# A change to a kernel

A Trainium2 kernel in raw Bass. Each change is traced through the code before it is run; then its result is given, and at the end why.

## The inputs

From the reference program:

~~~python
kernel_name = 'mk_cond_seq_d2_seqx_r4_d025d2'
~~~

The reference program's inputs, by name, type and shape:

~~~text
x: float32 [32, 256, 256]
itok_B_34_63: int32 [32]
fside_Bx16xSxS_0: float32 [32, 16, 256, 256]
condB_safetyscore: float32 [32]
mask_Bx1xSxS_bk0: bool [32, 1, 256, 256]
L0_cond_W_ada: float32 [256, 512]
L0_cond_b_ada: float32 [512]
L0_cond_Wq: float32 [256, 256]
L0_cond_bq: float32 [256]
L0_cond_Wk: float32 [256, 256]
L0_cond_bk: float32 [256]
L0_cond_Wv: float32 [256, 256]
L0_cond_bv: float32 [256]
L0_cond_Wo: float32 [256, 256]
L0_cond_bo: float32 [256]
L0_cond_W1: float32 [256, 1024]
L0_cond_b1: float32 [1024]
L0_cond_W2: float32 [1024, 256]
L0_cond_b2: float32 [256]
L0_cond_g2: float32 [256]
L0_cond_beta2: float32 [256]
L1_cond_U: float32 [256, 32]
L1_cond_V: float32 [256, 32]
L1_cond_safety_bias: float32 [256]
L1_cond_gate_w1: float32 [64, 256]
L1_cond_gate_b1: float32 [64]
L1_cond_gate_w2: float32 [1, 64]
L1_cond_gate_b2: float32 [1]
L1_cond_resp_w: float32 [256, 32]
L1_cond_resp_b: float32 [256]
~~~

## The kernel

This version passes the check below. Parts that the changes do not touch are left out, as marked.

~~~python
from contextlib import ExitStack
import numpy as np
import concourse.bass as bass
from concourse import mybir
F32 = mybir.dt.float32
F32R = mybir.dt.float32r
BF16 = mybir.dt.bfloat16
I32 = mybir.dt.int32
U8 = mybir.dt.uint8
ALU = mybir.AluOpType
ACT = mybir.ActivationFunctionType
P = 128
B, S, D = 32, 256, 256
H, HD = 16, 16
F = 1024
R = 32
GW = 64
QT = S // P
DC = D // P
FC = F // P
# ... lines 21 to 36 left out
HI_LO = [(0, 0), (0, 1), (1, 0)]
U_ACT = [0, 2]
def u_done(owner_has, b, j):
    return 2 * b.n + sum(1 for k in range(j + 1) if (k in U_ACT) == owner_has)
def f32(a):
    return a.bitcast(F32)
class Batch:
    def __init__(self, off, i=None):
        self.par = off % 2
        self.half = off // 2 if i is None else i + off // 2
        self.n = off if i is None else 2 * i + off
        self.off, self.i = off, i
    def plus(self, k):
        return Batch(self.off + k, self.i)
# ... lines 51 to 54 left out
def run_batches(eng, first, loop_from, loop_to, last, body):
    for b in range(first, loop_from):
        body(Batch(b), b)
    with eng.Fori(0, (loop_to - loop_from) // 2) as i:
        for off in range(2):
            body(Batch(loop_from + off, i), None)
    for b in range(loop_to, last):
        body(Batch(b), b)
def attention_block_kernel(nc, x, itok, fside, score, mask, W_ada, b_ada, Wq, bq, Wk, bk, Wv, bv, Wo, bo,
                           W1, b1, W2, b2, g2, beta2, U, V, safety_bias, gate_w1T, gate_b1, gate_w2T, gate_b2,
                           resp_wT, resp_b, freqs, out):
    with ExitStack() as ctx:
        def sb(name, shape, dt=F32):
            return ctx.enter_context(nc.sbuf_tensor(name, shape, dt))
        def sem(name):
            return ctx.enter_context(nc.semaphore(name))
# ... lines 71 to 76 left out
        ident = sb("ident", [P, P]); later = sb("later", [P, R, R]); expo = sb("expo", [P, 2, 2])
# ... lines 78 to 82 left out
        gw1 = sb("gw1", [P, DC, GW]); gb1 = sb("gb1", [P, GW]); gw2 = sb("gw2", [P, GW]); gb2 = sb("gb2", [P, 1]); gb2h = sb("gb2h", [P, 1])
# ... lines 84 to 102 left out
        pv_sb = sb("pv_sb", [P, 2, NG, S]); rec = sb("rec", [P, QT, H]); ctxn = sb("ctxn", [P, QT, D]); ctxT = sb("ctxT", [P, DC, S]); x2s = sb("x2s", [P, 2, QT, D])
# ... lines 104 to 107 left out
        w2s = [lay("w2_high", [P, FC, D], w2s_at), lay("w2_rest", [P, FC, D], w2s_at + 4 * FC * D)]
        gTs_at = w2s_at + 4 * 2 * FC * D
        gTs = [lay("gT_high", [P, 2, FC, S], gTs_at), lay("gT_rest", [P, 2, FC, S], gTs_at + 4 * 2 * FC * S)]
        hT_parts = lay("hT_parts", [P, 2, 2, DC, S], vt_at)
        hTs = [hT_parts[:, :, k] for k in range(2)]
        hidTs = [lay("hidT_high", [P, DC, S], xt_at), lay("hidT_rest", [P, DC, S], xt_at + 4 * DC * S)]
        us = [lay("u_high", [P, DC, P], xres_at), lay("u_rest", [P, DC, P], xres_at + 4 * DC * P)]
        ts, zs = lay("t_parts", [P, D], xres_at + 4 * 2 * DC * P), lay("z_parts", [P, S], xres_at + 4 * (2 * DC * P + D))
# ... lines 116 to 125 left out
        th = carve(4, 2, S)
        hid = carve(2, QT, D)
        y2 = carve(2, QT, D)
        yb = carve(2, QT, D)
        yn = carve(QT, D)
        hT = carve(DC, S)
        up = carve(4, 2, S)
        gT = carve(FC, S)
        hidT = carve(DC, S)
        rsp = carve(QT, D)
        fin = carve(2, QT, D)
        pooled = sb("pooled", [P, DC]); h1 = sb("h1", [P, GW]); h1w = sb("h1w", [P, GW]); zsum = sb("zsum", [P, 1]); gth = sb("gth", [P, 1]); strg = sb("strg", [P, 2])
        st6b = sb("st6b", [P, QT, 6]); mvb = sb("mvb", [P, 2, QT, 2]); vpeb = sb("vpeb", [P, QT]); rstdb = sb("rstdb", [P, QT]); mnegb = sb("mnegb", [P, QT]); nmrb = sb("nmrb", [P, QT])
        bank = [ctx.enter_context(nc.psum_tensor(f"bank{i}", [P, 512], F32)) for i in range(8)]
        def tiles2(i):
            return bank[i][:].rearrange("p (a s) -> p a s", a=2)
        score_ps = [tiles2(r) for r in range(HG)]
# ... lines 143 to 148 stand in the diff
        s_act0 = sem("s_act0"); s_adaps = sem("s_adaps");
        s_gcol = sem("s_gcol"); s_gram = sem("s_gram"); s_gii = sem("s_gii"); s_gnrm = sem("s_gnrm"); s_gp = sem("s_gp"); s_grec = sem("s_grec"); s_gcoef = sem("s_gcoef"); s_gprod = sem("s_gprod"); s_gupd = sem("s_gupd"); s_gself = sem("s_gself")
        s_rm = sem("s_rm"); s_rmc = sem("s_rmc")
        s_x = [sem("s_x0"), sem("s_x1")]; s_mk = [sem("s_mk0"), sem("s_mk1")]; s_bias = [sem(f"s_bias{i}") for i in range(RING)]
        s_x2st = [sem("s_x2st0"), sem("s_x2st1")]
        s_maskv = sem("s_maskv"); s_masked = sem("s_masked"); s_pool = sem("s_pool"); s_rstd = sem("s_rstd")
        s_stats6 = sem("s_stats6"); s_stats = sem("s_stats"); s_reduced = sem("s_reduced"); s_ptd = sem("s_ptd"); s_xT = sem("s_xT")
        s_qev = sem("s_qev"); s_kev = sem("s_kev"); s_v = sem("s_v"); s_xres = sem("s_xres"); s_rec = sem("s_rec"); s_ctxn = sem("s_ctxn"); s_x2 = sem("s_x2")
        s_xn = sem("s_xn"); s_exp = sem("s_exp"); s_pta = sem("s_pta"); s_pvc = sem("s_pvc"); s_ctxT = sem("s_ctxT")
        s_qk = sem("s_qk"); s_tp = sem("s_tp"); s_pv = sem("s_pv"); s_xtp = sem("s_xtp"); s_qp = sem("s_qp"); s_kp = sem("s_kp"); s_vp = sem("s_vp"); s_xb = sem("s_xb")
        s_cn = sem("s_cn"); s_cT = sem("s_cT"); s_o = sem("s_o")
# ... lines 160 to 165 stand in the diff
            return w.rearrange("(c p) n -> p c n", p=P)
        def load_x01(sp, i):
            sp.dma_start(xt[:, i], x[i].rearrange("(t p) d -> p t d", p=P)).then_inc(s_x[i], 16)
        loads_t = [(tti[:], itok.partition_broadcast(P)), (frq[:], freqs.rearrange("(p a) -> p a", a=1)), (scr[:], score.partition_broadcast(P))]
        loads_ada = [(wada[:], columns(W_ada)), (bada[:], b_ada)]
        loads_att = [(wv[:], columns(Wv)), (bvb[:], bv.partition_broadcast(P)), (bob[:], bo.partition_broadcast(P)), (wo[:], columns(Wo)),
                     (uv[:, 0], columns(U)), (uv[:, 1], columns(V))]
        loads_rest = [(dst, src, s_load) for dst, src in [
            (w1[:], W1.rearrange("(c p) n -> p c n", p=P)), (w2[:], W2.rearrange("(c p) n -> p c n", p=P)),
            (b1c[:], b1), (g2c[:], g2), (be2c[:], beta2), (b2b[:], b2.partition_broadcast(P)),
            (cb[:], resp_b.partition_broadcast(P)), (cb2[:], safety_bias.partition_broadcast(P)),
            (gw1[:], gate_w1T.rearrange("(c p) n -> p c n", p=P)),
            (gb1[:], gate_b1.partition_broadcast(P)), (gw2[:], gate_w2T.rearrange("p a -> (p a)").partition_broadcast(P)), (gb2[:], gate_b2.partition_broadcast(P)),
# ... lines 179 to 190 left out
        def _(sp):
            for dst, src in loads_t:
                sp.dma_start(dst, src).then_inc(s_load_t, 16)
            load_x01(sp, 0)
            for dst, src in loads_ada:
                sp.dma_start(dst, src).then_inc(s_load_ada, 16)
            sp.dma_start(wq[:], columns(Wq)).then_inc(s_load_q, 16)
            sp.dma_start(wk[:], columns(Wk)).then_inc(s_load_k, 16)
            for t, src in enumerate((bq, bk)):
                sp.dma_start(bqr[:, t], src).then_inc(s_load_qkb, 16)
            def load_mask(b):
                sp.dma_start(mk[:, b.par], mask[bass.ds(b.n, 1)].rearrange("a c (t p) k -> p (a c t) k", p=P)).then_inc(s_mk[b.par], 16)
            def load_bias(b, c):
                slot = 2 * b.par + c
                for qt in range(QT):
                    sp.dma_start(ring[:, slot, qt], bias_chunk(b, c, qt)).then_inc(s_bias[slot], 16)
            def load_x(b):
                sp.wait_ge(s_xn, b.n - 1)
                sp.dma_start(xt[:, b.par], x_view(b)).then_inc(s_x[b.par], 16)
# ... lines 210 to 217 left out
            def store_x2(b):
                sp.wait_ge(s_x2, b.n + 1)
                sp.dma_start(x2_d[bass.ds(b.n, 1)].rearrange("a (t p) d -> p (a t) d", p=P), x2s[:, b.par]).then_inc(s_x2st[b.par], 16)
            def load_y(b):
                sp.wait_ge(s_x2st[b.par], 16 * b.half + 16)
                sp.dma_start(y2[:, b.par], x2_d[bass.ds(b.n, 1)].rearrange("a (t p) d -> p (a t) d", p=P)).then_inc(s_y[b.par], 16)
            def body(b, n):
                if n is None or n + 3 < B:
                    load_x(b.plus(3))
                if n == B - 3:
                    for dst, src, loaded in loads_rest:
                        sp.dma_start(dst, src).then_inc(loaded, 16)
                    load_y(Batch(0))
                    load_y(Batch(1))
                if n is None or 1 <= n < B - 1:
                    sp.wait_ge(s_tp, H * b.n)
# ... lines 234 to 236 left out
                if n is None or n + 2 < B:
                    sp.wait_ge(s_maskv, b.n + 1)
                    sp.nop(nofuse=True)
                    load_mask(b.plus(2))
                if n is None or n + 2 < B:
                    sp.wait_ge(s_tp, H * b.n + CH)
                    load_bias(b.plus(2), 0)
            run_batches(sp, 0, 3, B - 3, B, body)
            def store_out(b):
                sp.wait_ge(s2_fin, b.n + 1)
                sp.dma_start(out[bass.ds(b.n, 1)].rearrange("a (t p) d -> p (a t) d", p=P), fin[:, b.par]).then_inc(s_out[b.par], 16)
            store_x2(Batch(B - 2))
            def next_y(b):
                sp.wait_ge(s2_yn, b.n + 1)
                sp.wait_ge(s2_yb, b.n + 1)
                load_y(b.plus(2))
# ... lines 253 to 266 stand in the diff
            nc.gpsimd.memset(later[:], 1.0)
            nc.gpsimd.memset(expo[:, 0], -0.5)
            nc.gpsimd.memset(expo[:, 1], 0.5).then_inc(s_gp, 1)
            pool.wait_ge(s_gp, 1)
            nc.gpsimd.affine_select(out=ident[:], in_=ident[:], compare_op=ALU.not_equal, fill=1.0, base=0,
                                    pattern=[[-1, P]], channel_multiplier=1)
            nc.gpsimd.affine_select(out=later[:], in_=later[:], compare_op=ALU.is_gt, fill=0.0, base=0,
                                    pattern=[[-1, R], [1, R]], channel_multiplier=0).then_inc(s_const, 1)
            pool.wait_ge(s_const, 1)
            def gs_norm(i):
# ... lines 277 to 281 left out
                nc.gpsimd.tensor_scalar(nrme[:], nrm[:], GS_EPS, 1.0, ALU.add, ALU.mult).then_inc(s_gnrm, 1)
            def gs_update(i):
                pool.wait_ge(s_gcoef, i + 1)
                pool.nop(nofuse=True)
                for a in range(2):
                    for c in range(DC):
                        ins = nc.gpsimd.tensor_scalar(gprod[:, a, c], coef[:, a], qcol[:, a, c:c + 1], 1.0, ALU.mult, ALU.mult)
                ins.then_inc(s_gprod, 1)
                pool.wait_ge(s_gprod, i + 1)
                nc.gpsimd.tensor_tensor(uv[:], uv[:], gprod[:], ALU.add).then_inc(s_gupd, 1)
            def inv_std(b):
# ... lines 293 to 296 left out
                nc.gpsimd.tensor_scalar(vpe[:], mv[:, :, 1], LN_EPS, 1.0, ALU.add, ALU.mult)
                nc.gpsimd.tensor_scalar(mneg[:], mv[:, :, 0], -1.0, 1.0, ALU.mult, ALU.mult).then_inc(s_pool, 1)
# ... lines 299 to 301 left out
                nc.gpsimd.tensor_tensor(nmr[:], mneg[:], rstd[:], ALU.mult).then_inc(s_rstd, 1)
# ... lines 303 to 310 left out
            def mask_values(b):
# ... lines 312 to 315 left out
                nc.gpsimd.tensor_scalar(maskv[:], mk[:, b.par], MASKED, 1.0, ALU.mult, ALU.mult).then_inc(s_maskv, 1)
                pool.wait_ge(s_maskv, b.n + 1)
            def add_mask(b, g):
# ... lines 319 to 321 left out
                for qt in range(QT):
                    v = ring[:, slot, qt, h0:h0 + HG]
                    m = maskv[:, qt:qt + 1].to_broadcast([P, HG, S])
                    nc.gpsimd.tensor_tensor(v, v, m, ALU.add).then_inc(s_masked, 1)
            def inv_std2(b):
# ... lines 327 to 331 left out
                nc.gpsimd.tensor_scalar(mnegb[:], mvb[:, b.par, :, 0], -1.0, 1.0, ALU.mult, ALU.mult).then_inc(s2_pool, 1)
# ... lines 333 to 337 left out
                nc.gpsimd.tensor_tensor(nmrb[:], mnegb[:], rstdb[:], ALU.mult).then_inc(s2_rstd, 1)
            def add_b2(b):
                pool.wait_ge(s_y[b.par], 16 * b.half + 16)
                if b.i is not None or b.off >= 2:
                    pool.wait_ge(s2_hid, b.n - 1)
                nc.gpsimd.tensor_tensor(yb[:, b.par], y2[:, b.par], b2b[:].unsqueeze(1).to_broadcast([P, QT, D]), ALU.add).then_inc(s2_yb, 1)
# ... lines 344 to 372 left out
            def body2(b, n):
# ... lines 374 to 379 left out
        def _(dve):
# ... lines 381 to 402 left out
            nc.vector.tensor_scalar(turns[:, 0], ang[:], 1.0 / TWO_PI, None, ALU.mult)
            link(nc.vector.tensor_scalar(turns[:, 1], ang[:], 1.0 / TWO_PI, 0.25, ALU.mult, ALU.add))
            link(nc.vector.tensor_scalar(turns[:], turns[:], MAGIC, None, ALU.add))
            link(nc.vector.tensor_scalar(turns[:], turns[:], -MAGIC, None, ALU.add))
            link(nc.vector.scalar_tensor_tensor(red[:], turns[:], -C1, ang[:].unsqueeze(1).to_broadcast([P, 2, B]), ALU.mult, ALU.add))
            link(nc.vector.scalar_tensor_tensor(red2[:], turns[:], -C2, red[:], ALU.mult, ALU.add))
            link(nc.vector.scalar_tensor_tensor(red[:], turns[:], -C3, red2[:], ALU.mult, ALU.add))
            link(nc.vector.tensor_scalar(red[:, 1], red[:, 1], float(np.pi / 2), None, ALU.add))
# ... lines 411 to 414 left out
            for a in range(2):
                ins = nc.vector.tensor_copy(perm[:].rearrange("p (r a d) -> p a r d", r=HG, a=2)[:, a], ident[:].rearrange("p (d a r) -> p a r d", d=HD, a=2)[:, a])
# ... lines 417 to 427 left out
            for a in range(2):
                nc.vector.tensor_scalar(by_head[:, :, a], by_dim[:, :, a], HD ** -0.5, None, ALU.mult)
            dve.wait_ge(s_sin, 1)
            link(nc.vector.scalar_tensor_tensor(emb[:], sct[:], 1.0, sc[:], ALU.add, ALU.mult))
            nc.vector.tensor_scalar(emb[:], emb[:], 0.5, None, ALU.mult).then_inc(s_emb, 1)
            nc.vector.tensor_scalar(modh[:], modt[:], 0.25, 0.25, ALU.mult, ALU.add)
            dve.wait_ge(s_bqk, 1)
            perm_ps = bank[6][:, 0:2 * DC].rearrange("p (t c) -> p t c", t=2)
            nc.vector.tensor_scalar(bqk[:, 0], perm_ps[:, 0], HD ** -0.5, None, ALU.mult)
            link(nc.vector.tensor_copy(bqk[:, 1], perm_ps[:, 1]))
            for a in range(2):
                nc.vector.tensor_scalar(bqm[:, a], bqk[:, 0], half[:, a:a + 1], None, ALU.mult)
            by_dim, by_head = heads_in_rows(wk, wkp)
            dve.wait_ge(s_load_k, 16)
# ... lines 442 to 447 stand in the diff
                nc.vector.tensor_scalar(adaS[:, c], bank[5][:, c * B:(c + 1) * B], bada[:, c:c + 1], 1.0, ALU.add, ALU.add)
            for c in range(DC):
                link(nc.vector.tensor_scalar(adaB[:, c], bank[5][:, (DC + c) * B:(DC + c + 1) * B], bada[:, DC + c:DC + c + 1], None, ALU.add))
            def gs_products(b):
                i = b.n
                dve.wait_ge(s_gram, i + 1)
                if b.i is not None or b.off >= 1:
                    dve.wait_ge(s_gcoef, i)
                nc.vector.tensor_copy(gii[:], gs_ps[:, :, bass.ds(i, 1)].rearrange("p a r -> p (a r)"))
                ahead = later[:, bass.ds(i, 1)].to_broadcast([P, 2, R])
                nc.vector.scalar_tensor_tensor(gsb[:], gs_ps, -1.0, ahead, ALU.mult, ALU.mult).then_inc(s_gii, 1)
# ... lines 459 to 461 left out
            def response_matrix():
                dve.wait_ge(s_rm, 1)
                nc.vector.tensor_copy(gram[:], bank[4][0:R, 0:R].unsqueeze(1).to_broadcast([R, HG, R]))
                nc.vector.tensor_copy(t1[:], bank[4][0:R, D:2 * D]).then_inc(s_rmc, 1)
            def reduce_head(b, h):
# ... lines 467 to 469 left out
                for qt in range(QT):
# ... lines 471 to 474 left out
                    nc.vector.tensor_tensor_reduce(out=v, in0=score_ps[h % HG][:, qt], in1=v, scale=-1.0, scalar=ROW_MAX_NEG,
                                                   op0=ALU.add, op1=ALU.min, accum_out=nmax[:, b.par, h, qt:qt + 1]).then_inc(s_reduced, 1)
# ... lines 477 to 480 left out
            def xT_out(b):
                dve.wait_ge(s_xtp, b.n + 1)
                for c in range(DC):
                    ins = nc.vector.tensor_scalar(xT[:, c], prep_ps[:, c], adaS[:, c, bass.ds(b.n, 1)], adaB[:, c, bass.ds(b.n, 1)], ALU.mult, ALU.add)
# ... lines 485 to 492 left out
            def k_out(b):
                dve.wait_ge(s_kp, b.n + 1)
                nc.vector.tensor_tensor(kT[:, b.par], prep_ps, bqk[:, 1].unsqueeze(2).to_broadcast([P, DC, S]), ALU.add).then_inc(s_kev, 1)
# ... lines 496 to 501 left out
            def xres_out(b):
# ... lines 503 to 505 left out
                nc.vector.tensor_tensor(xres[:, b.par], prep_ps, bob[:].unsqueeze(1).to_broadcast([P, QT, D]), ALU.add).then_inc(s_xres, 1)
            def normalise_ctx(b, qt):
# ... lines 508 to 511 left out
                nc.vector.tensor_tensor(ctxn[:, qt].rearrange("p (h d) -> p h d", d=HD), heads[:, :, 0:HD],
                                        rec[:, qt].unsqueeze(2).to_broadcast([P, H, HD]), ALU.mult).then_inc(s_ctxn, 1)
            def x2_out(b):
# ... lines 515 to 518 left out
                nc.vector.tensor_tensor(x2s[:, b.par], tail_ps, xres[:, b.par], ALU.add).then_inc(s_x2, 1)
# ... lines 520 to 549 left out
            def split_up_weights(part):
# ... lines 551 to 554 left out
                else:
                    dve.wait_ge(s2_w, 1)
                    nc.vector.tensor_tensor(w1s[1], w1[:], f32(w1s[0]), ALU.subtract).then_inc(s2_wl, 1)
            def split_down_weights(part):
                if part == 0:
                    nc.vector.tensor_scalar(w2s[0], w2[:], 0.5, None, ALU.mult).then_inc(s2_w, 1)
                else:
                    dve.wait_ge(s2_w, 2)
                    nc.vector.scalar_tensor_tensor(w2s[1], w2[:], 0.5, f32(w2s[0]), ALU.mult, ALU.subtract).then_inc(s2_wl, 1)
            def hT_rest(b):
# ... lines 565 to 567 left out
                nc.vector.tensor_tensor(hTs[1][:, b.par], hT, f32(hTs[0][:, b.par]), ALU.subtract).then_inc(s2_hl, 1)
# ... lines 569 to 635 left out
            def gate_pair(b, j):
                dve.wait_ge(s2_th, 4 * b.n + j + 1)
                if j in U_ACT:
                    dve.wait_ge(s2_ua, u_done(True, b, j))
                else:
# ... lines 641 to 644 left out
                    ins.then_inc(s2_u, 1)
                    dve.wait_ge(s2_u, u_done(False, b, j))
                if b.i is not None or b.off >= 1:
                    dve.wait_ge(s2_gl, 4 * (b.n - 1) + j + 1)
                nc.vector.scalar_tensor_tensor(gT[:, 2 * j:2 * j + 2], th[:, j], 1.0, up[:, j], ALU.add, ALU.mult).then_inc(s2_g, 1)
            def gT_rest(b, j):
                dve.wait_ge(s2_gh, 4 * b.n + j + 1)
                if b.i is not None or b.off >= 2:
                    dve.wait_ge(s2_dn, b.n - 1)
                pair = slice(2 * j, 2 * j + 2)
                nc.vector.tensor_tensor(gTs[1][:, b.par, pair], gT[:, pair], f32(gTs[0][:, b.par, pair]), ALU.subtract).then_inc(s2_gl, 1)
            def hid_out(b):
                dve.wait_ge(s2_dn, b.n + 1)
                dve.wait_ge(s2_yb, b.n + 1)
                if b.i is not None or b.off >= 2:
                    dve.wait_ge(s2_fin, b.n - 1)
                nc.vector.tensor_tensor(hid[:, b.par], tiles2(4), yb[:, b.par], ALU.add).then_inc(s2_hid, 1)
            def gate_hidden(b):
                dve.wait_ge(s2_h1p, b.n + 1)
                nc.vector.scalar_tensor_tensor(h1[:], bank[6][:, 0:GW], 1.0 / S, gb1[:], ALU.mult, ALU.add).then_inc(s2_h1, 1)
            def gate_sum(b):
                dve.wait_ge(s2_h1, b.n + 1)
                if b.i is not None or b.off >= 1:
                    dve.wait_ge(s2_z, b.n)
                dve.nop(nofuse=True)
                nc.vector.scalar_tensor_tensor(h1w[:], h1[:], 0.0, gw2[:], ALU.max, ALU.mult, accum_out=zsum[:]).then_inc(s2_zs, 1)
            def strength(b):
                dve.wait_ge(s2_z, b.n + 1)
                if b.i is not None or b.off >= 1:
                    dve.wait_ge(s2_fin, b.n)
                nc.vector.tensor_scalar(strg[:, b.par:b.par + 1], gth[:], 1.0, modh[:, bass.ds(b.n, 1)], ALU.add, ALU.mult).then_inc(s2_str, 1)
            def hidT_rest(b):
                dve.wait_ge(s2_hidT, b.n + 1)
                if b.i is not None or b.off >= 1:
                    dve.wait_ge(s2_zp, b.n)
                nc.vector.tensor_tensor(hidTs[1], hidT, f32(hidTs[0]), ALU.subtract).then_inc(s2_hidl, 1)
            def z_rest(b):
                dve.wait_ge(s2_zh, b.n + 1)
                nc.vector.tensor_tensor(zs[2 * R:4 * R], z_ps[2 * R:4 * R], f32(zs[2 * R:4 * R]), ALU.subtract).then_inc(s2_zl, 1)
            def rsp_out(b):
                dve.wait_ge(s2_r, b.n + 1)
                if b.i is not None or b.off >= 1:
                    dve.wait_ge(s2_fin, b.n)
                nc.vector.tensor_tensor(rsp[:], tiles2(5), cb[:].unsqueeze(1).to_broadcast([P, QT, D]), ALU.add).then_inc(s2_rs, 1)
            def fin_out(b):
                dve.wait_ge(s2_hid, b.n + 1)
                dve.wait_ge(s2_rs, b.n + 1)
                dve.wait_ge(s2_str, b.n + 1)
                if b.i is not None or b.off >= 2:
                    dve.wait_ge(s_out[b.par], 16 * b.half)
                nc.vector.scalar_tensor_tensor(fin[:, b.par], rsp[:], strg[:, b.par:b.par + 1], hid[:, b.par], ALU.mult, ALU.add).then_inc(s2_fin, 1)
            def response_parts():
                dve.wait_ge(s2_m, 1)
                nc.vector.tensor_tensor(us[1].rearrange("p c (k r) -> p c k r", k=HG), uv[:, 0].unsqueeze(2).to_broadcast([P, DC, HG, R]),
                                        f32(us[0]).rearrange("p c (k r) -> p c k r", k=HG), ALU.subtract)
                for k in (1, 3):
# ... lines 701 to 706 stand in the diff
            normalise_ctx(last, 0)
            gate_pair(zero, 0)
            normalise_ctx(last, 1)
            gate_pair(zero, 1)
            gT_rest(zero, 0)
            split_down_weights(1)
            gate_pair(zero, 2)
            gT_rest(zero, 1)
            hT_rest(Batch(1))
            stats2(Batch(2))
            gate_pair(zero, 3)
            x2_out(last)
            response_matrix()
            gT_rest(zero, 2)
            def body2(b, n):
# ... lines 722 to 724 left out
                if tail2:
                    hidT_rest(b.plus(-2))
                if main:
                    gate_pair(b, 0)
                if tail:
                    gT_rest(b.plus(-1), 3)
                if tail2:
                    gate_hidden(b.plus(-2))
# ... lines 733 to 736 left out
                if main:
                    gate_pair(b, 1)
                    gT_rest(b, 0)
                    if n is None or n + 1 < B:
                        hT_rest(b.plus(1))
                if tail2:
                    gate_sum(b.plus(-2))
                    z_rest(b.plus(-2))
                if main:
                    gate_pair(b, 2)
# ... lines 747 to 760 stand in the diff
                act.dma_start(dst, src).then_inc(s_load_att, 16)
            act.wait_ge(s_red, 1)
            nc.scalar.activation(sc[:], red[:], ACT.Sin).then_inc(s_act0, 1)
            act.wait_ge(s_act0, 1)
            act.wait_ge(s_load_t, 16 * len(loads_t))
            nc.scalar.activation(modt[:], scr[:], ACT.Tanh, scale=0.5)
            nc.scalar.activation(sct[:], sc[:], ACT.Tanh, scale=0.5).then_inc(s_sin, 1)
            def exp_head(b, h):
# ... lines 769 to 773 left out
            def copy_pT(b, h):
                act.wait_ge(s_tp, H * b.n + h + 1)
                free_pT(act, b, h)
                nc.scalar.activation(pT[:, h % (2 * HG)], tp_ps[h % 2], ACT.Copy).then_inc(s_pta, 1)
            def pv_out(b, g):
# ... lines 779 to 781 left out
                nc.scalar.activation(pv_sb[:, b.par, g], pv_ps, ACT.Copy).then_inc(s_pvc, 1)
            def ctxT_out(b):
                act.wait_ge(s_cT, b.n + 1)
                nc.scalar.activation(ctxT[:], tail_ps, ACT.Copy).then_inc(s_ctxT, 1)
            def column(i):
                return uv[:, :, :, bass.ds(i, 1)].rearrange("p a c r -> p a (c r)")
            def gs_column(i):
                nc.scalar.activation(ucol[:], column(i), ACT.Copy).then_inc(s_gcol, 1)
            def gs_coefficients(i):
                act.wait_ge(s_grec, i + 1)
                for a in range(2):
                    nc.scalar.activation(qcol[:, a], ucol[:, a], ACT.Copy, scale=rnrm[:, a:a + 1])
                    ins = nc.scalar.activation(coef[:, a], gsb[:, a], ACT.Copy, scale=rnrm[:, a:a + 1])
                ins.then_inc(s_gcoef, 1)
            def gs_write(i):
                act.wait_ge(s_gupd, i + 1)
                act.nop(nofuse=True)
                nc.scalar.activation(column(i), qcol[:], ACT.Copy).then_inc(s_gself, 1)
# ... lines 800 to 808 left out
            def hT_out(b):
# ... lines 810 to 814 left out
                ins.then_inc(s2_hf, 1)
                act.wait_ge(s2_hf, b.n + 1)
                if b.i is not None or b.off >= 2:
                    act.wait_ge(s2_up, 4 * (b.n - 1))
                nc.scalar.activation(hTs[0][:, b.par], hT, ACT.Copy).then_inc(s2_hT, 1)
            def tanh_pair(b, j):
# ... lines 821 to 826 left out
                if j in U_ACT:
                    for f in range(2):
                        ins = nc.scalar.activation(up[:, j, f], tiles2(j)[:, f], ACT.Identity, bias=b1c[:, 2 * j + f:2 * j + f + 1])
                    ins.then_inc(s2_ua, 1)
            def gT_high(b, j):
                act.wait_ge(s2_g, 4 * b.n + j + 1)
                if b.i is not None or b.off >= 2:
                    act.wait_ge(s2_dn, b.n - 1)
                pair = slice(2 * j, 2 * j + 2)
                nc.scalar.activation(gTs[0][:, b.par, pair], gT[:, pair], ACT.Copy).then_inc(s2_gh, 1)
            def hidT_out(b):
                act.wait_ge(s2_hidp, b.n + 1)
                if b.i is not None or b.off >= 1:
                    act.wait_ge(s2_zp, b.n)
                    act.wait_ge(s2_h1p, b.n)
                    act.wait_ge(s2_hidl, b.n)
# ... lines 843 to 846 left out
                nc.scalar.activation(hidTs[0], hidT, ACT.Copy).then_inc(s2_hidT, 1)
            def z_high(b):
                act.wait_ge(s2_zp, b.n + 1)
                if b.i is not None or b.off >= 1:
                    act.wait_ge(s2_r, b.n)
                nc.scalar.activation(zs, z_ps, ACT.Copy).then_inc(s2_zh, 1)
            def gate2(b):
                act.wait_ge(s2_zs, b.n + 1)
                if b.i is not None or b.off >= 1:
                    act.wait_ge(s2_str, b.n)
                nc.scalar.activation(gth[:], zsum[:], ACT.Tanh, bias=gb2h[:], scale=0.5).then_inc(s2_z, 1)
# ... lines 858 to 917 left out
            last = Batch(B - 1)
            def response_high():
# ... lines 920 to 922 left out
                nc.scalar.activation(ts, t_ps, ACT.Copy).then_inc(s2_m, 1)
            pv_out(last, 2)
            pv_out(last, 3)
# ... lines 926 to 931 left out
            gT_high(zero, 0)
            ctxT_out(last)
            yn_out(Batch(1))
            tanh_pair(zero, 2)
            gT_high(zero, 1)
            hT_out(Batch(1))
            tanh_pair(zero, 3)
            gT_high(zero, 2)
            def body2(b, n):
# ... lines 941 to 945 left out
                if tail:
                    gT_high(b.plus(-1), 3)
# ... lines 948 to 950 left out
                if main:
                    tanh_pair(b, 1)
                    gT_high(b, 0)
                if main:
                    if n is None or n + 1 < B:
                        hT_out(b.plus(1))
                if tail2:
                    z_high(b.plus(-2))
                if main:
                    tanh_pair(b, 2)
                    gT_high(b, 1)
                    if n is None or n + 2 < B:
# ... lines 963 to 974 stand in the diff
            def ada():
                pe.wait_ge(s_emb, 1)
                pe.wait_ge(s_load_ada, 16 * len(loads_ada))
                for n in range(2 * DC):
                    for c in range(2):
                        ins = mm(bank[5][:, n * B:(n + 1) * B], wada[:, c, n * P:(n + 1) * P], emb[:, c], start=(c == 0), stop=(c == 1))
                ins.then_inc(s_adaps, 1)
            def bias_rows():
                pe.wait_ge(s_perm, 1)
                pe.wait_ge(s_load_qkb, 32)
                mm(bank[6][:, 0:2 * DC], perm[:], bqr[:].rearrange("p t c -> p (t c)"), start=True, stop=True).then_inc(s_bqk, 1)
            def gs_gram(b, n):
# ... lines 987 to 991 left out
                for a in range(2):
                    for c in range(DC):
                        ins = mm(gs_ps[:, a], ucol[:, a, c:c + 1].to_broadcast([P, P]), uv[:, a, c], start=(c == 0), stop=(c == DC - 1))
                ins.then_inc(s_gram, 1)
            def response_matrix(step):
                if step == 0:
                    pe.wait_ge(s_gself, R)
                    pe.wait_ge(s_reduced, 2 * H * B)
                    for c in range(DC):
                        mm(bank[4][0:R, 0:R], uv[:, 1, c], uv[:, 1, c], start=(c == 0), stop=(c == DC - 1))
                    ins = mm(bank[4][0:R, D:2 * D], uv[0:R, 0, 0], respT[:], start=True, stop=True)
                if step == 1:
                    pe.wait_ge(s_rmc, 1)
                    ins = mm(t_ps, gram[:].rearrange("p k r -> p (k r)"), t1[:], start=True, stop=True)
# ... lines 1006 to 1017 left out
            def transposes(b, h):
                slot = 2 * b.par + h // CH
                if b.i is not None or H * b.off + h >= 2:
                    last, bb = (h - 2, b) if h >= 2 else (h - 2 + H, b.plus(-1))
                    if last in ACT_HEADS:
                        pe.wait_ge(s_pta, copied(ACT_HEADS, bb, last))
                    else:
                        pe.wait_ge(s_ptd, copied(DVE_HEADS, bb, last))
# ... lines 1026 to 1124 left out
            def y_transpose(b):
                pe.wait_ge(s2_yn, b.n + 1)
                if b.i is not None or b.off >= 1:
                    pe.wait_ge(s2_hf, b.n)
# ... lines 1129 to 1195 left out
            last = Batch(B - 1)
            def up_pair(b, j):
# ... lines 1198 to 1201 left out
                if b.i is not None or b.off >= 1:
                    if j in U_ACT:
                        pe.wait_ge(s2_ua, u_done(True, b.plus(-1), j))
                    else:
                        pe.wait_ge(s2_u, u_done(False, b.plus(-1), j))
# ... lines 1207 to 1213 left out
            def down(b, t):
                if t == 0 and (b.i is not None or b.off >= 1):
                    pe.wait_ge(s2_hid, b.n)
                elif t == 0:
                    pe.wait_ge(s2_wl, 2)
                for f in range(FC):
                    if t == 0 and f % 2 == 0:
                        pe.wait_ge(s2_gl, 4 * b.n + f // 2 + 1)
# ... lines 1222 to 1226 left out
            def hid_transpose(b):
                pe.wait_ge(s2_hid, b.n + 1)
                if b.i is not None or b.off >= 1:
                    pe.wait_ge(s2_h1, b.n)
                    pe.wait_ge(s2_zl, b.n)
# ... lines 1232 to 1235 left out
            def gate_h1(b):
                pe.wait_ge(s2_hidf, b.n + 1)
                for c in range(DC):
                    ins = mm(bank[6][:, 0:GW], pooled[:, c:c + 1].to_broadcast([P, P]), gw1[:, c], start=(c == 0), stop=(c == DC - 1))
                ins.then_inc(s2_h1p, 1)
            def reduce_z(b):
                pe.wait_ge(s2_hidl, b.n + 1)
                pe.wait_ge(s2_h1, b.n + 1)
                if b.i is not None or b.off >= 1:
                    pe.wait_ge(s2_zl, b.n)
                else:
                    pe.wait_ge(s2_ml, 1)
                for c in range(DC):
                    for k, (kw, kx) in enumerate(HI_LO):
                        ins = mm(z_ps, us[kw][:, c], hidTs[kx][:, c], start=(c == 0 and k == 0), stop=(c == DC - 1 and k == len(HI_LO) - 1))
                ins.then_inc(s2_zp, 1)
            def response(b):
                pe.wait_ge(s2_zl, b.n + 1)
                if b.i is not None or b.off >= 1:
                    pe.wait_ge(s2_rs, b.n)
                for t in range(QT):
                    ins = mm(tiles2(5)[:, t], zs[:, t * P:(t + 1) * P], ts, start=True, stop=True)
                ins.then_inc(s2_r, 1)
            zero = Batch(0)
            pv(last, 3)
            pe.wait_ge(s_reduced, 2 * H * B)
            up_pair(zero, 0)
            ctx_natural(last, 0)
            up_pair(zero, 1)
            ctx_natural(last, 1)
            up_pair(zero, 2)
            ctx_transpose(last, False)
            y_transpose(Batch(1))
            up_pair(zero, 3)
            project_o(last, False)
            response_matrix(0)
            def body2(b, n):
# ... lines 1273 to 1282 left out
                if tail2:
                    gate_h1(b.plus(-2))
                if tail:
                    down(b.plus(-1), 0)
                if tail2:
                    reduce_z(b.plus(-2))
                if main:
                    up_pair(b, 2)
                if tail:
                    down(b.plus(-1), 1)
                if tail2:
                    response(b.plus(-2))
                if main:
# ... lines 1296 to 1302 stand in the diff
    from concourse.bass_utils import run_bass_kernel_spmd as _run
    a = {k: np.asarray(v) for k, v in inputs.items()}
    feeds = {
        "x": a["x"], "itok": a["itok_B_34_63"], "fside": a["fside_Bx16xSxS_0"], "score": a["condB_safetyscore"],
        "mask": a["mask_Bx1xSxS_bk0"],
    }
    feeds.update({n: a["L0_cond_" + n] for n in _NAMES})
    for n in ('Wq', 'bq', 'Wk', 'bk'):
        w = feeds[n]
# ... lines 1312 to 1325 left out
    aps["out"] = nc.dram_tensor("out_0", (B, S, D), F32, kind="ExternalOutput").ap()
# ... lines 1327 to 1329 left out
~~~

## The check

Each version is built for the chip and then run in the instruction-level simulator with its race detector on. The run must end, and the outputs must be finite and agree with the reference within bounds. A version can fail by a data race, a semaphore race, a deadlock, NaN or inf, wrong values, a read of memory that it has not written, or a refusal by the build. The simulator fills memory that was never written with NaN and refuses most reads of bytes that still belong to an earlier tile. The race detector takes semaphore waits and drains, with what follows from them, as order. Queue order serves between TensorE's matmuls and transposes, except in the row-tile case below; on another engine it does not order a compute instruction's write after an earlier compute instruction's read, whatever the distance. It also counts as data races, when nothing orders them, two engines on one PSUM bank and 32-partition quadrant, reads included; two matmuls from different row tiles of one tiling mode into one bank and quadrant; and two Pool instructions in which different Q7 cores both read or both write the same 16 partitions, the cores being counted from each operand's start partition. A wait on an engine's compute instruction covers its earlier compute instructions. Most reads of SBUF or PSUM bytes last written under another tensor's name are refused, padding included.

## Change 1, to the kernel above

~~~diff
--- before.py
+++ after.py
@@ -143,6 +143,11 @@
         tp_ps = [tiles2(4), tiles2(5)]
         pv_ps, nat_ps, tail_ps = bank[6][:, 0:S], bank[6], tiles2(6)
         prep_ps = tiles2(7)
+        down3 = [tiles2(4)[:, 0], tiles2(0)[:, 1]]
+        hidT3 = [tiles2(1 + t)[:, :, 0:P] for t in range(QT)]
+        z3 = [bank[7][:, 0:P], bank[6][:, S:S + P]]
+        resp3 = [tiles2(5)[:, 0], tiles2(4)[:, 1]]
+        rows3 = [slice(t * P, (t + 1) * P) for t in range(QT)]
         z_ps, t_ps = bank[6][:, S:2 * S], bank[5][:, 0:D]
         gs_ps = bank[7][:, 0:2 * R].rearrange("p (a r) -> p a r", a=2)
         s_load = sem("s_load"); s_load_ada = sem("s_load_ada"); s_load_att = sem("s_load_att"); s_load_t = sem("s_load_t"); s_load_q = sem("s_load_q"); s_load_k = sem("s_load_k"); s_load_qkb = sem("s_load_qkb"); s_perm = sem("s_perm"); s_bqk = sem("s_bqk"); s_const = sem("s_const"); s_dve0 = sem("s_dve0"); s_red = sem("s_red"); s_sin = sem("s_sin"); s_emb = sem("s_emb")
@@ -160,6 +165,9 @@
         s_y = [sem("s_y0"), sem("s_y1")]; s_out = [sem("s_out0"), sem("s_out1")]
         s2_six = sem("s2_six"); s2_stats = sem("s2_stats"); s2_pool = sem("s2_pool"); s2_rstd = sem("s2_rstd"); s2_yb = sem("s2_yb"); s2_yn = sem("s2_yn")
         s2_yt = sem("s2_yt"); s2_hT = sem("s2_hT"); s2_up = sem("s2_up"); s2_th = sem("s2_th"); s2_u = sem("s2_u"); s2_ua = sem("s2_ua"); s2_w = sem("s2_w"); s2_wl = sem("s2_wl"); s2_hf = sem("s2_hf"); s2_hl = sem("s2_hl"); s2_gh = sem("s2_gh"); s2_gl = sem("s2_gl"); s2_hidf = sem("s2_hidf"); s2_hidl = sem("s2_hidl"); s2_m = sem("s2_m"); s2_ml = sem("s2_ml"); s2_zp = sem("s2_zp"); s2_zh = sem("s2_zh"); s2_zl = sem("s2_zl"); s2_g = sem("s2_g"); s2_dn = sem("s2_dn")
+        s3_dn = sem("s3_dn"); s3_hid = sem("s3_hid"); s3_tp = sem("s3_tp"); s3_hf = sem("s3_hf"); s3_hl = sem("s3_hl"); s3_pool = sem("s3_pool"); s3_z = sem("s3_z")
+        s3_h1p = sem("s3_h1p"); s3_zh = sem("s3_zh"); s3_zl = sem("s3_zl"); s3_r = sem("s3_r"); s3_rs = sem("s3_rs"); s3_fin = sem("s3_fin")
+        pooled3 = sb("pooled3", [P, DC * QT])
         s2_hid = sem("s2_hid"); s2_hidp = sem("s2_hidp"); s2_hidT = sem("s2_hidT"); s2_r = sem("s2_r"); s2_h1p = sem("s2_h1p"); s2_h1 = sem("s2_h1"); s2_zs = sem("s2_zs")
         s2_z = sem("s2_z"); s2_str = sem("s2_str"); s2_rs = sem("s2_rs"); s2_fin = sem("s2_fin")
         def columns(w):
@@ -253,14 +261,18 @@
             def body2(b, n):
                 if n is None or n + 2 < B:
                     next_y(b)
-                if n is None or n >= 2:
+                if n is None or 2 <= n <= B:
                     store_out(b.plus(-2))
+                if n == B + 1:
+                    for t in range(QT):
+                        sp.wait_ge(s3_fin, t + 1)
+                        sp.dma_start(out[B - 1, rows3[t]], fin[:, 1, t]).then_inc(s_out[1], 16)
             next_y(Batch(0))
             store_x2(Batch(B - 1))
             sp.wait_ge(s_pv, NG * B)
             run_batches(sp, 1, 3, B - 3, B + 2, body2)
             for par in range(2):
-                sp.wait_ge(s_out[par], 16 * B // 2)
+                sp.wait_ge(s_out[par], 16 * B // 2 + 16 * par)
         @block.gpsimd
         def _(pool):
             nc.gpsimd.memset(ident[:], 0.0)
@@ -442,6 +454,7 @@
             for a in range(2):
                 nc.vector.tensor_copy(by_head[:, :, a], by_dim[:, :, a])
             nc.vector.memset(pooled[:], 0.0)
+            nc.vector.memset(pooled3[:], 0.0)
             dve.wait_ge(s_adaps, 1)
             dve.wait_ge(s_load_ada, 16 * len(loads_ada))
             for c in range(DC):
@@ -701,6 +714,53 @@
                     rows = slice(R * k, R * (k + 1))
                     ins = nc.vector.tensor_tensor(ts[rows], t_ps[rows], f32(ts[rows]), ALU.subtract)
                 ins.then_inc(s2_ml, 1)
+            def hid_half(t):
+                dve.wait_ge(s3_dn, t + 1)
+                dve.wait_ge(s2_yb, B)
+                dve.wait_ge(s2_fin, B - 2)
+                nc.vector.tensor_tensor(hid[:, 1, t], down3[t], yb[:, 1, t], ALU.add).then_inc(s3_hid, 1)
+            def hidT_rest_half(t):
+                dve.wait_ge(s3_hf, t + 1)
+                nc.vector.tensor_tensor(hidTs[1][:, :, rows3[t]], hidT3[t], f32(hidTs[0][:, :, rows3[t]]), ALU.subtract).then_inc(s3_hl, 1)
+            def z_rest_half(t):
+                dve.wait_ge(s3_zh, t + 1)
+                nc.vector.tensor_tensor(zs[2 * R:4 * R, rows3[t]], z3[t][2 * R:4 * R], f32(zs[2 * R:4 * R, rows3[t]]), ALU.subtract).then_inc(s3_zl, 1)
+            def gate_hidden_last():
+                dve.wait_ge(s3_h1p, 1)
+                nc.vector.scalar_tensor_tensor(h1[:], bank[3][:, 0:GW], 1.0 / S, gb1[:], ALU.mult, ALU.add).then_inc(s2_h1, 1)
+            def rsp_half(t):
+                dve.wait_ge(s3_r, t + 1)
+                dve.wait_ge(s2_fin, B - 1)
+                nc.vector.tensor_tensor(rsp[:, t], resp3[t], cb[:], ALU.add).then_inc(s3_rs, 1)
+            def fin_half(t):
+                dve.wait_ge(s3_rs, t + 1)
+                dve.wait_ge(s2_str, B)
+                dve.wait_ge(s_out[1], 16 * (B // 2 - 1))
+                nc.vector.scalar_tensor_tensor(fin[:, 1, t], rsp[:, t], strg[:, 1:2], hid[:, 1, t], ALU.mult, ALU.add).then_inc(s3_fin, 1)
+            def last_two():
+                gone, rest = Batch(B - 2), Batch(B - 1)
+                hidT_rest(gone)
+                gT_rest(rest, 3)
+                gate_hidden(gone)
+                gate_sum(gone)
+                fin_out(Batch(B - 3))
+                hid_half(0)
+                z_rest(gone)
+                strength(gone)
+                hidT_rest_half(0)
+                hid_half(1)
+                rsp_out(gone)
+                hidT_rest_half(1)
+                z_rest_half(0)
+                fin_out(gone)
+                z_rest_half(1)
+                gate_hidden_last()
+                gate_sum(rest)
+                rsp_half(0)
+                rsp_half(1)
+                strength(rest)
+                fin_half(0)
+                fin_half(1)
             zero, last = Batch(0), Batch(B - 1)
             gs_reciprocal(B - 1)
             split_down_weights(0)
@@ -747,14 +807,19 @@
                     gT_rest(b, 1)
                 if tail:
                     hid_out(b.plus(-1))
+                if n == B - 1:
+                    gT_rest(b, 2)
                 if tail2:
                     strength(b.plus(-2))
                     rsp_out(b.plus(-2))
-                    fin_out(b.plus(-2))
+                    if n != B - 1:
+                        fin_out(b.plus(-2))
                 if main:
                     gate_pair(b, 3)
-                    gT_rest(b, 2)
-            run_batches(dve, 1, 3, B - 3, B + 2, body2)
+                    if n != B - 1:
+                        gT_rest(b, 2)
+            run_batches(dve, 1, 3, B - 3, B, body2)
+            last_two()
         @block.scalar
         def _(act):
             for dst, src in loads_att:
@@ -963,12 +1028,39 @@
                         yn_out(b.plus(2))
                 if tail2:
                     gate2(b.plus(-2))
+                if n == B - 1:
+                    gT_high(b, 2)
                 if main:
                     tanh_pair(b, 3)
-                    gT_high(b, 2)
+                    if n != B - 1:
+                        gT_high(b, 2)
                 if tail:
                     hidT_out(b.plus(-1))
-            run_batches(act, 1, 3, B - 3, B + 2, body2)
+            def hidT_half(t):
+                act.wait_ge(s3_tp, t + 1)
+                act.wait_ge(s2_zp, B - 1)
+                nc.scalar.activation(hidTs[0][:, :, rows3[t]], hidT3[t], ACT.Copy).then_inc(s3_hf, 1)
+            def pool_half(t):
+                act.wait_ge(s2_hidl, B - 1)
+                act.wait_ge(s3_hl, t + 1)
+                for c in range(DC):
+                    ins = nc.scalar.activation(hidT[:, c, rows3[t]], hidT3[t][:, c], ACT.Copy, accum_out=pooled3[:, QT * c + t:QT * c + t + 1])
+                ins.then_inc(s3_pool, 1)
+            def z_high_half(t):
+                act.wait_ge(s3_z, t + 1)
+                act.wait_ge(s2_r, B - 1)
+                nc.scalar.activation(zs[:, rows3[t]], z3[t], ACT.Copy).then_inc(s3_zh, 1)
+            run_batches(act, 1, 3, B - 3, B, body2)
+            gT_high(last, 3)
+            gate2(Batch(B - 2))
+            z_high(Batch(B - 2))
+            hidT_half(0)
+            pool_half(0)
+            hidT_half(1)
+            z_high_half(0)
+            pool_half(1)
+            z_high_half(1)
+            gate2(last)
         @block.tensor
         def _(pe):
             mm = nc.tensor.matmul
@@ -1296,7 +1388,66 @@
                     up_pair(b, 3)
                 if tail:
                     hid_transpose(b.plus(-1))
-            run_batches(pe, 1, 3, B - 3, B + 2, body2)
+            def up_read(j):
+                if j in U_ACT:
+                    pe.wait_ge(s2_ua, u_done(True, last, j))
+                else:
+                    pe.wait_ge(s2_u, u_done(False, last, j))
+            def down_half(t, blocks):
+                if t == 0 and blocks[0] == 0:
+                    pe.wait_ge(s2_hid, B - 1)
+                if t == 1 and blocks[0] == 0:
+                    up_read(0)
+                for f in blocks:
+                    if t == 0 and f % 2 == 0:
+                        pe.wait_ge(s2_gl, 4 * (B - 1) + f // 2 + 1)
+                    for k, (kx, kw) in enumerate(HI_LO):
+                        ins = mm(down3[t], gTs[kx][:, 1, f, rows3[t]], w2s[kw][:, f],
+                                 start=(f == 0 and k == 0), stop=(f == FC - 1 and k == len(HI_LO) - 1))
+                if blocks[-1] == FC - 1:
+                    ins.then_inc(s3_dn, 1)
+            def hid_transpose_half(t):
+                pe.wait_ge(s3_hid, t + 1)
+                up_read(1 + t)
+                for c in range(DC):
+                    ins = nc.tensor.transpose(hidT3[t][:, c], hid[:, 1, t, c * P:(c + 1) * P], ident[:])
+                ins.then_inc(s3_tp, 1)
+            def gate_h1_last():
+                pe.wait_ge(s3_pool, QT)
+                up_read(3)
+                for k in range(DC * QT):
+                    ins = mm(bank[3][:, 0:GW], pooled3[:, k:k + 1].to_broadcast([P, P]), gw1[:, k // QT], start=(k == 0), stop=(k == DC * QT - 1))
+                ins.then_inc(s3_h1p, 1)
+            def reduce_z_half(t):
+                pe.wait_ge(s3_hl, t + 1)
+                if t == 0:
+                    pe.wait_ge(s2_hf, B)
+                else:
+                    pe.wait_ge(s2_zl, B - 1)
+                for c in range(DC):
+                    for k, (kw, kx) in enumerate(HI_LO):
+                        ins = mm(z3[t], us[kw][:, c], hidTs[kx][:, c, rows3[t]], start=(c == 0 and k == 0), stop=(c == DC - 1 and k == len(HI_LO) - 1))
+                ins.then_inc(s3_z, 1)
+            def response_half(t):
+                pe.wait_ge(s3_zl, t + 1)
+                pe.wait_ge(s2_rs, B - 1)
+                mm(resp3[t], zs[:, rows3[t]], ts, start=True, stop=True).then_inc(s3_r, 1)
+            run_batches(pe, 1, 3, B - 3, B, body2)
+            down_half(0, range(0, FC - 2))
+            gate_h1(Batch(B - 2))
+            down_half(1, range(0, 2))
+            down_half(0, range(FC - 2, FC))
+            reduce_z(Batch(B - 2))
+            down_half(1, range(2, FC - 2))
+            hid_transpose_half(0)
+            down_half(1, range(FC - 2, FC))
+            response(Batch(B - 2))
+            reduce_z_half(0)
+            hid_transpose_half(1)
+            reduce_z_half(1)
+            response_half(0)
+            gate_h1_last()
+            response_half(1)
 _NAMES = ['W_ada', 'b_ada', 'Wq', 'bq', 'Wk', 'bk', 'Wv', 'bv', 'Wo', 'bo', 'W1', 'b1', 'W2', 'b2', 'g2', 'beta2']
 def kernel(**inputs):
     import concourse.bacc as _bacc
~~~

### Trace

1. Hunks in order.
 - Views: `down3` (bank 4 low half, bank 0 high half), `hidT3` (banks 1, 2), `z3` (bank 7 0:128, bank 6 256:384), `resp3` (bank 5 low, bank 4 high), `rows3`.
 - Thirteen `s3_*` semaphores and `pooled3` [128,4].
 - SP: batch 31 stored in two halves; final `s_out[1]` wait 272.
 - DVE: memset of `pooled3`; half functions; `last_two`; in n=31 `gT_rest(31,2)` moves earlier and `fin_out(29)` moves out; loop ends at B.
 - ACT: `gT_high(31,2)` ahead of `tanh_pair(31,3)`; half functions and tail.
 - PE: half functions and tail; loop ends at B.

2. Coverage. The loops now stop after n=31, whose body handles main 31, tail 30, tail2 29. Left over are `gT` pair 3 of 31, all of 30's tail2, and 31's down, hidden, gate, z, response and fin. ACT's tail has `gT_high(last, 3)`, `gate2(Batch(B - 2))`, `z_high(Batch(B - 2))`; `hidT_out(30)` ran at the end of n=31. DVE has `hidT_rest(gone)` through `fin_out(gone)`, plus `fin_out(Batch(B - 3))`, the one skipped. PE has `gate_h1`, `reduce_z`, `response` of 30. Nothing is lost or done twice.

3. Moved instructions in n=31. Does `gT_high(31,2)` before `tanh_pair(31,3)` close a cycle? It needs `s2_g` from `gate_pair(31,2)`, which needs `tanh_pair(31,2)`, earlier on ACT. On DVE `gT_rest(31,2)` follows `hid_out(30)`, which needs down(30) on PE. PE's down(30,1) precedes `up_pair(31,3)` and needs nothing from tanh 3. `gate2(29)` needs `gate_sum(29)`, earlier on DVE. No cycle. `s2_gh` and `s2_gl` keep their order of increments.

4. down_half(0, 0..5): `s2_hid >= 31` means bank 4 was read by `hid_out(30)`. The gl waits are 125, 126, 127; the last is `gT_rest(31,2)`. `down_half(1, 0..1)` waits `up_read(0)`: `s2_ua >= 2*31+1 = 63`, ACT's Identity reads of bank 0. The tanh read of that bank is earlier on ACT, and pair 0 is not copied by DVE. Blocks 6, 7 of half 0 wait `s2_gl >= 128`, given by DVE's second tail instruction. Half 1 needs no gl wait, as its blocks follow half 0's same blocks on PE. Each accumulation begins with one start in its own bank; no other start hits bank 4 or 0 until `response_half(1)`, after half 0 has finished. `gate_h1` and `reduce_z` interleave in bank 6 only. `s3_dn` reaches 1, then 2. Shapes: lhsT [128,128], rhs [128,256], output [128,256].

5. `hid_half(t)`: `hid[:, 1]` was last read by `fin_out(29)` (`s2_fin >= 30`, issued just before) and by PE's transpose of 29, older than `s3_dn`. Half 0 reads bank 4 while PE writes banks 0, 6, 5. Is bank 4 rewritten too soon by `response_half(1)`? It waits `s3_zl >= 2`, from a DVE instruction well after `hid_half(0)`. Closed.

6. `hid_transpose_half`: banks 1 and 2. `up_read(1)`: `s2_u >= 63`; `gate_pair` waits `s2_th` first, so both the ACT and DVE reads are covered. `up_read(2)`: `s2_ua >= 64`. Readers: `hidT_half(t)` on ACT, then DVE on `s3_hf`, then `pool_half(t)` on `s3_hl`. The ACT and DVE reads of one bank are therefore strictly alternated. When ACT is at `hidT_half(1)` in bank 2, DVE can only be in another bank.

7. SBUF under those. `hidT_half` overwrites `hidTs[0]`: `s2_zp >= 31` covers PE's reads, and `reduce_z(30)` itself waited `s2_hidl >= 31`, which covers DVE's read. `hidTs[1]` follows through `s3_hf`. `pool_half` overwrites `hidT`; its readers were DVE's `hidT_rest(30)` (`act.wait_ge(s2_hidl, B - 1)`) and ACT's own copy. ACT's queue alone would not order that write, but `hidT_rest(30)` waited `s2_hidT`, so the same wait closes it.

8. `pooled3`: is it zeroed before the accumulator writes, and is the column map right? The memset is early on DVE and `s3_hl` covers it. Columns QT*c+t are all four written; `gw1[:, k // QT]` gives c. A sum over four matmuls equals the two whole-row sums. Bank 3 waits `s2_u >= 64`. The low-level behaviour of `accum_out` is the same whether it stores or adds onto zero, since each column is used once.

9. z. `reduce_z_half(0)` writes bank 7 after `s2_hf >= 32`; `y_transpose` is gated by that same semaphore, so it marks the reads of the transpose output, though the reading lines are left out. `reduce_z_half(1)` writes bank 6 after `s2_zl >= 31`: z_rest(30) followed z_high(30), and `gate_hidden(30)` is earlier on DVE. `z_high_half` overwrites `zs` after `s2_r >= 31`; response(30) waited `s2_zl >= 31`, so DVE's reads are covered. DVE reads z3 after `s3_zh`. Start partitions are 64 throughout.

10. Response. `response_half(0)` writes bank 5 after `s2_rs >= 31`, the read by `rsp_out(30)`. `rsp_half(0)` may read bank 5 while PE writes bank 4: different banks. `rsp` was read by `fin_out(30)`, covered by `s2_fin >= 31`.

11. Gate. `gate_hidden_last` rewrites `h1`, read by `gate_sum(30)` on the same engine. Is anything ordering this? `s3_h1p` comes after `s3_pool >= 2`, from ACT after `gate2(30)`, which waited `s2_zs >= 31`. Ordered. `gate_sum(31)` waits `s2_h1 >= 32` and `s2_z >= 31`; gate2(31) waits `s2_str >= 31`; strength(31) waits `s2_z >= 32`, `s2_fin >= 31`. All are reached.

12. `fin_half` reads `hid[:, 1, t]` from DVE itself: `s3_rs` is an increment of a later DVE instruction and so covers `hid_half`. `strg` by `s2_str >= 32`. The wait `s_out[1] >= 240` matches the fifteen odd stores 1..29.

13. Deadlock walk. PE reaches `hid_transpose_half(0)` needing `s3_hid` 1; DVE before it needs gate_h1(30) and `gT_high(31,3)`, both available. response(30) needs z_rest(30), needing z_high(30), needing reduce_z(30), already issued. `reduce_z_half(0)` needs hidT_rest_half(0), after strength(30), after gate2(30): free. hid_half(1) needs `s3_dn` 2, issued. `hidT_rest_half(1)` follows rsp_out(30), whose response is issued. response_half(0) needs z_rest_half(0) only. z_rest_half(1) follows fin_out(30), which needs `s_out[0] >= 240`, the store of 28. gate_h1_last needs pool_half(1), needing hl 2. Then `response_half(1)`. No cycle.

14. SP. n=32 stores 30 (`s2_fin >= 31`, reached). n=33 waits `s3_fin` 1 and 2 and stores [128,256] halves. Total 15*16+32 = 272 = 256+16. The half stores share a semaphore, but only their full total is waited for; the 240 wait is met before the first half can be issued.

15. Resources. `pooled3` is small; the total cannot be formed. Thirteen semaphores join roughly 110 visible ones, under the 256 on the core, of which some are reserved. Pool's tail is left out; in the printed lines its `add_b2(31)` needs only `s2_hid >= 30`.

16. Weighing: no fault follows. The riskiest new access is reduce_z_half(0) into bank 7, closed by `pe.wait_ge(s2_hf, B)`; next is the overwrite of `h1`, closed through `gate2(30)`. The forecast is that the version passes, with residual risk in hidden lines.

Verdict before the run: it passes the check (chance of passing: 88 in 100).

### Result

The version passed the check.

## Why change 1 passed

A near version failed with a data race:

~~~text
PsumBankConflict: PSUM bank conflict (core 0): DVE READ(bank1) and the earlier Activation READ(bank1) both use PSUM bank 1, partitions 0-31, and nothing orders them: the earlier instruction is Activation instruction #2633 and engine DVE is only synchronized with Activation instructions through #2631.
Prior Instruction I-4535 : ACT Activation out=[dt.float32@pT_set+2304:[[4096, 128], [1, 128]], dt.float32@pooled3_set+2:[[4, 128], [1, 1]]] in=[dt.float32@bank1_set+256:[[512, 128], [1, 128]], 0, 1, 0] func=ActivationFunctionType.Copy  update:S[s3_pool]++1
[cut]
~~~

From that version to this one:

~~~diff
--- before.py
+++ after.py
@@ -1043,4 +1043,5 @@
             def pool_half(t):
                 act.wait_ge(s2_hidl, B - 1)
+                act.wait_ge(s3_hl, t + 1)
                 for c in range(DC):
                     ins = nc.scalar.activation(hidT[:, c, rows3[t]], hidT3[t][:, c], ACT.Copy, accum_out=pooled3[:, QT * c + t:QT * c + t + 1])
~~~

The weakest place is bank 1 (and bank 2 for the second half), which two engines read in turn: ACT in `hidT_half(t)`, DVE in `hidT_rest_half(t)`, then ACT again in `pool_half(t)`. DVE starts on `dve.wait_ge(s3_hf, t + 1)`, so it follows the first ACT read. Only `act.wait_ge(s3_hl, t + 1)` makes the pooling read follow DVE's read.

The near version lacks exactly that wait. Its earlier instruction is ACT's #2633, a Copy from `bank1_set+256` with its sum into `pooled3_set+2` and an update of `s3_pool`: this is `pool_half(0)` at c = 1. The message gives the other side only as a DVE read of bank 1, very likely `hidT_rest_half(0)`. DVE is synchronized through #2631, likely `hidT_half(0)`, so both pooling copies lie outside the order.

Two plain reads change no data, so data flow alone would ask for no order between them. The rule is about the bank: the check and the PSUM page of the Trainium skill both count two engines reading one bank and quadrant together as a collision. On trn2 the page reports the error for ScalarE against VectorE reads, mostly with wrong data, so this failure would matter there; neither version was run on a chip.

The trace in hindsight. The forecast was right. Step 6 decided it: it found the DVE read on `s3_hf` and `pool_half(t)` on `s3_hl` alternating in one bank, the pair that the near version left unordered.

Step 5 is false in "while PE writes banks 0, 6, 5": `hid_transpose_half(0)` waits for `s3_hid` 1 before `response` of 30 can write bank 5. Step 13 is false in "needs z_rest_half(0) only": `response_half` also waits `s2_rs >= 31`, which the earlier `rsp_out(gone)` gives. Step 15 is false in that `add_b2(31)` "needs only `s2_hid >= 30`": its printed lines also wait for `s_y[1] >= 256`, the load of batch 31.

Step 8 guessed at `accum_out`. Steps 9 and 15 rested partly on left-out lines, the readers behind `s2_hf` and Pool's tail. The pass settles these under the simulator.

To carry over. When a tail is split into halves and an engine returns to a PSUM bank for a second read, check that it waits for the other engine's read of that bank, since two reads collide too.
